# A change to a kernel

A Trainium2 kernel in raw Bass. Each change is traced through the code before it is run; then its result is given, and at the end why.

## The inputs

From the reference program:

~~~python
kernel_name = 'mk_xattn_ffn_d2_seqx_r4_824b05'
~~~

The reference program's inputs, by name, type and shape:

~~~text
x: float32 [16, 100, 256]
ctx_1024: float32 [16, 361, 256]
L0_xattn_Wq: float32 [256, 256]
L0_xattn_bq: float32 [256]
L0_xattn_Wk: float32 [256, 256]
L0_xattn_bk: float32 [256]
L0_xattn_Wv: float32 [256, 256]
L0_xattn_bv: float32 [256]
L0_xattn_Wo: float32 [256, 256]
L0_xattn_bo: float32 [256]
L0_ffn_gate_w: float32 [8, 256]
L0_ffn_expert_bias: float32 [8]
L0_ffn_w_up: float32 [8, 352, 256]
L0_ffn_w_down: float32 [8, 256, 352]
L0_ffn_shared_w_up: float32 [352, 256]
L0_ffn_shared_w_down: float32 [256, 352]
L1_xattn_W_q: float32 [256, 256]
L1_xattn_W_k: float32 [256, 256]
L1_xattn_W_v: float32 [256, 256]
L1_xattn_W_o: float32 [256, 256]
L1_ffn_weight: float32 [256, 256]
L1_ffn_bias: float32 [256]
~~~

## The kernel

This version passes the check below. Parts that the changes do not touch are left out, as marked.

~~~python
import concourse.bass as bass
from concourse import mybir
from contextlib import ExitStack
F32 = mybir.dt.float32
BF16 = mybir.dt.bfloat16
I32 = mybir.dt.int32
ALU = mybir.AluOpType
ACT = mybir.ActivationFunctionType
AX = mybir.AxisListType
BATCH, TOK, KEYS, DM = 16, 100, 361, 256
NH, HD = 16, 16
P = 128
KC = DM // P
HPC = P // HD
ROWS = NH * TOK
NT = -(-ROWS // P)
LAST_ROWS = ROWS - (NT - 1) * P
NG = -(-NT // 2)
KCH = [(c * P, min(P, KEYS - c * P)) for c in range(-(-KEYS // P))]
# ... lines 20 to 30 stand in the diff
NHC = len(HCH)
HPADDED = NHC * P
# ... lines 33 to 39 left out
PICKED = 1.0e30
TICKS = 4 * NG
# ... lines 42 to 47 stand in the diff
    def n(self, per_batch, more=0):
        return self.off * per_batch + more
class Step:
    def __init__(self, off):
        self.off = off
    def batch(self, lag):
        b = self.off - lag
        return Batch(b) if 0 <= b < BATCH else None
FIRST_STEP, LAST_STEP = -1, 18
def wait(eng, sem, value):
    if value > 0:
        eng.wait_ge(sem, value)
class Bank:
    def __init__(self, full, free, plan):
        self.full, self.free, self.plan = full, free, plan
    def before(self, step, use):
        n = 0
        for j in range(FIRST_STEP, step.off):
            n += sum(0 <= j - lag < BATCH for _, lag in self.plan)
        for u, lag in self.plan:
            if u == use:
                break
            n += 0 <= step.off - lag < BATCH
        return n
    def wait_free(self, eng, step, use):
        wait(eng, self.free, self.before(step, use))
    def wait_full(self, eng, step, use):
        wait(eng, self.full, self.before(step, use) + 1)
    def wait_read(self, eng, step, use):
        wait(eng, self.free, self.before(step, use) + 1)
def attention_ffn_kernel(nc, a, out):
    with ExitStack() as ctx:
        def sb(name, shape, dt=F32):
            return ctx.enter_context(nc.sbuf_tensor(name, shape, dt))
        def sem(name):
            return ctx.enter_context(nc.semaphore(name))
        WNAMES = ["wq0", "wk0", "wv0", "wo0", "wq1", "wk1", "wv1", "wo1"]
        W = {n: sb(n + "_sb", [P, KC, DM]) for n in WNAMES}
        bq0, bk0, bv0 = (sb(n + "_sb", [P, KC]) for n in ("bq0", "bk0", "bv0"))
        bo0, bff = (sb(n + "_sb", [TOK, DM]) for n in ("bo0", "bff"))
        ebias = sb("ebias_sb", [TOK, NE])
# ... lines 89 to 95 stand in the diff
        w_down = sb("w_down_sb", [P, NE, NHC, DM], BF16)
        sw_up = sb("sw_up_sb", [P, KC, HPADDED])
        sw_down = sb("sw_down_sb", [P, NHC, DM])
        w_ff_q = sb("w_ff_q", [P, KC, DM])
        X = [sb(f"Xin{q}", [TOK, DM]) for q in (0, 1)]
# ... lines 101 to 103 left out
        mv = sb("mv", [TOK, 4, 2])
        rstd = sb("rstd", [TOK, 4])
# ... lines 106 to 113 stand in the diff
        V1 = [sb(f"V1_{q}", [P, NKC, NH, VW]) for q in (0, 1)]
        KP, KS = sb("KP", [P, KC, KEYS]), sb("KS", [P, KC, KEYS])
# ... lines 116 to 122 stand in the diff
        V8 = sb("V8", [P, 2, TOPK_ROUNDS, 8])
        nb0 = sb("nb0", [P, NR])
        nb1 = sb("nb1", [P, NT])
        PT0, PT1 = sb("PT0", [P, NKC, ROWS]), sb("PT1", [P, NKC, ROWS])
# ... lines 127 to 141 left out
        XE = sb("XE", [TOK, NE, DM], BF16)
        XET = sb("XET", [P, NE, KC, TOK], BF16)
# ... lines 144 to 146 left out
        WQW.append(H2[:, :, :].rearrange("p c n -> p (c n)")[:, 0:2 * KC * DM].bitcast(F32))
        HS, HS2 = sb("HS", [P, NHC, TOK]), sb("HS2", [P, NHC, TOK])
        qs = sb("qs", [P, 3, 2 * NB])
# ... lines 150 to 158 stand in the diff
        zeroed = sem("zeroed")
        x_loaded, ctx_loaded, ctx1_loaded, stored = sem("x_loaded"), sem("ctx_loaded"), sem("ctx1_loaded"), sem("stored")
        moe_staged, moe_cast = sem("moe_staged"), sem("moe_cast")
        wff_loaded, wff_scaled, wff_rounded, wff_binade = sem("wff_loaded"), sem("wff_scaled"), sem("wff_rounded"), sem("wff_binade")
        wff_y, wff_full, wff_ready = sem("wff_y"), sem("wff_full"), sem("wff_ready")
        dve_chain, gp_chain = sem("dve_chain"), sem("gp_chain")
        sp_settled = sem("sp_settled")
        pe_settled, dve_settled, gp_settled = sem("pe_settled"), sem("dve_settled"), sem("gp_settled")
# ... lines 167 to 172 stand in the diff
        mv_ready = [sem(f"mv_ready{n}") for n in range(4)]
        xn_ready = [sem(f"xn_ready{n}") for n in range(4)]
        x1_ready, xb_ready, x3b_ready = sem("x1_ready"), sem("xb_ready"), sem("x3b_ready")
        qb0_ready, qb1_ready, k1_ready = sem("qb0_ready"), sem("qb1_ready"), sem("k1_ready")
        k1_swapped, q1_swapped = sem("k1_swapped"), sem("q1_swapped")
# ... lines 178 to 209 stand in the diff
            return NR - 1 if t == NT - 1 else t % (NR - 1)
        def r_of(t):
# ... lines 212 to 221 stand in the diff
                ("rope_c", rope_c), ("rope_s", rope_s)]
        N_LATE = len(LATE) + 3
        N_ZEROED = 1
        MOE_STAGES = 4
        EH = NE // 2
# ... lines 227 to 272 left out
            def settle():
                sp.sem_inc(sp_settled, 1)
# ... lines 275 to 338 left out
        def _(pe):
            def mm(o, l, r, start=True, stop=True):
                return nc.tensor.matmul(o, l, r, start=start, stop=stop)
            def settle():
                pe.sem_inc(pe_settled, 1)
            def project(rhs_of, lhs_of, o):
# ... lines 345 to 384 stand in the diff
                    last = nc.tensor.transpose(C[0:TOK, q * P:(q + 1) * P], CT[:, q, :], ident[:, :])
                last.then_inc(done, 1)
            def transposed(bank, ps, st, use, src, n=TOK):
                bank.wait_free(pe, st, use)
                for c in range(KC):
                    last = nc.tensor.transpose(ps[:, c * TOK:(c + 1) * TOK], src[:, c * P:(c + 1) * P], ident[0:n, 0:n])
                last.then_inc(bank.full, 1)
            def keys(bank, ps, st, use, w, m, cx):
                bank.wait_free(pe, st, use)
                return project(lambda c: cx[:, c, :], lambda c: W[w][:, c, m * P:(m + 1) * P], ps[:, 0:KEYS])
            def values(bank, ps, st, use, w, c, cx):
# ... lines 396 to 446 stand in the diff
                    if st.off == 1:
                        pe.wait_ge(moe_cast, MOE_STAGES)
# ... lines 449 to 451 left out
                for n, x in enumerate(UPS[u]):
                    e, h = x // NHC, x % NHC
                    last = project(lambda c: XET[:, e, c, :], lambda c: w_up[:, c, e, h * P:(h + 1) * P], PA[:, n * TOK:(n + 1) * TOK])
# ... lines 455 to 463 left out
            def work(st, k):
# ... lines 465 to 564 left out
                if tail:
# ... lines 566 to 568 left out
                    if k == 26:
                        B.wait_read(pe, st, "xqT")
                        B.wait_free(pe, st, "ff")
                        project(lambda c: w_ff_q[:, c, :], lambda c: XNT[3][:, c, :], PB[0:TOK, 0:DM]).then_inc(B.full, 1)
            def step(st):
                prep, att0, mid, att1, tail = (st.batch(x) for x in (-1, 0, 1, 2, 3))
                if st.off == 1:
# ... lines 576 to 622 stand in the diff
        @block.scalar
        def _(act):
            def read(bank, st, use, pairs, func=ACT.Copy):
                bank.wait_full(act, st, use)
                for n, (dst, src, bias) in enumerate(pairs):
                    last = nc.scalar.activation(dst, src, func if bias is None else ACT.Identity, **({} if bias is None else {"bias": bias}))
                last.then_inc(bank.free, 1)
            def read_tokens(bank, ps, st, use, dst, bias=None):
                if bias is None:
                    read(bank, st, use, [(dst[:, :, :], ps[:, 0:KC * TOK].rearrange("p (c n) -> p c n", c=KC), None)])
                else:
                    read(bank, st, use, [(dst[:, c, :], ps[:, c * TOK:(c + 1) * TOK], bias[:, c:c + 1]) for c in range(KC)])
# ... lines 635 to 648 stand in the diff
            def hidden_units(st, u):
                if u >= 2:
                    square(st, u - 2)
                n = len(UPS[u])
                wait(act, h_ready, st.batch(1).n(len(UPS), max(u - 2, 0)))
                read(A, st, f"up{u}", [(HR[u % 3][:, 0:n, :], PA[:, 0:n * TOK].rearrange("p (c n) -> p c n", c=n), None)], ACT.Relu)
            def work(st, k):
# ... lines 656 to 731 left out
                if st.off == 0 and k in (3, 7, 11, 15):
# ... lines 733 to 735 left out
                    if part < 2:
                        for c in range(KC):
                            last = nc.scalar.activation(w_up[:, c, es, 0:HID], stage_up[:, c], ACT.Copy)
                    else:
                        nc.scalar.activation(w_down[:, es, 0:2, :], stage_down[:, :, 0:2, :], ACT.Copy)
                        last = nc.scalar.activation(w_down[0:HCH[2][1], es, 2, :], stage_down[0:HCH[2][1], :, 2, :], ACT.Copy)
# ... lines 742 to 775 stand in the diff
        @block.vector
        def _(dve):
# ... lines 778 to 784 left out
            def settle():
                dve.sem_inc(dve_settled, 1)
# ... lines 787 to 799 left out
            def side(st, h):
# ... lines 801 to 865 left out
                if prep:
                    if h == 16:
                        dve.wait_ge(x_loaded, prep.n(16, 16))
# ... lines 869 to 879 stand in the diff
                        marks["w"] = link(nc.vector.tensor_reduce(qs[:, 0, :], WQW[0].rearrange("p (b k) -> p b k", k=BLK), AX.X, ALU.max,
                                                                  apply_absolute_value=True))
# ... lines 882 to 893 left out
            def gating(st, q):
# ... lines 895 to 915 left out
                if q == 51:
                    linked(marks["g"])
                    wait(dve, xe1_ready, mid.n(1))
                    nc.vector.scalar_tensor_tensor(gates[:, :], gmark[:, 0:NE], 0.5 * PICKED, gsc[:, :], ALU.is_ge, ALU.mult).then_inc(gates_ready, 1)
            def step(st):
                b = st.batch(0)
                for g in range(NG):
                    tiles = [t for t in (2 * g, 2 * g + 1) if t < NT]
                    for r in range(TOPK_ROUNDS):
# ... lines 925 to 935 stand in the diff
                                    settle()
# ... lines 937 to 947 left out
                        gating(st, 4 * k + 1)
# ... lines 949 to 956 stand in the diff
                                    settle()
# ... lines 958 to 960 left out
                                if r == 0:
                                    ins.then_inc(s0_read, 1)
# ... lines 963 to 982 left out
        def _(gp):
# ... lines 984 to 990 left out
            def settle():
                gp.sem_inc(gp_settled, 1)
            def layer_norm(b, x, n, free=None):
                gp.wait_ge(mv_ready[n], b.n(1, 1))
# ... lines 995 to 998 left out
                linked(m)
# ... lines 1000 to 1019 stand in the diff
                    if mid and k == 8:
# ... lines 1021 to 1040 stand in the diff
                            link(nc.gpsimd.tensor_tensor(KP[:, :, :], KP[:, :, :], rope_c[:, :].unsqueeze(1).to_broadcast([P, KC, KEYS]), ALU.mult))
                        if k == 26:
                            gp.wait_ge(q1_swapped, mid.n(32, 32))
                            c = rope_c[:, 0:TOK].unsqueeze(1).to_broadcast([P, KC, TOK])
                            s = rope_s[:, 0:TOK].unsqueeze(1).to_broadcast([P, KC, TOK])
                            link(nc.gpsimd.tensor_tensor(QR[:, 0], QR[:, 0], c, ALU.mult))
                            linked(link(nc.gpsimd.tensor_tensor(QR[:, 1], QR[:, 1], s, ALU.mult)))
# ... lines 1048 to 1057 stand in the diff
                            nc.gpsimd.tensor_tensor(HS2[:, :, :], HS[:, :, :], HS[:, :, :], ALU.mult).then_inc(hs_ready, 1)
                        if k == 13:
                            gp.wait_ge(gates_ready, mid.n(1, 1))
                            settle()
                            for e in range(EH, NE):
                                last = nc.gpsimd.tensor_scalar(XE[:, e, :], XN[1][:, :], gates[:, e:e + 1], 1.0, ALU.mult, ALU.mult)
                            last.then_inc(xe1_ready, 1)
# ... lines 1065 to 1068 left out
                    if tail:
# ... lines 1070 to 1077 left out
                        if k == 14 and att1:
                            gp.wait_ge(binade_ready, tail.n(1, 1))
# ... lines 1080 to 1082 left out
                    if prep:
                        if k == 9:
                            layer_norm(prep, X[prep.par][:, :], 0)
                        if k in (17, 23):
# ... lines 1087 to 1094 stand in the diff
                                gp.wait_ge(late_loaded, 16 * N_LATE)
                            nc.gpsimd.tensor_tensor(X[prep.par][:, :], X[prep.par][:, :], bo0[:, :], ALU.add).then_inc(xb_ready, 1)
                    if st.off == 0:
                        if k == 2:
                            gp.wait_ge(wff_scaled, 1)
                            scaled(WQW[0], P, KC * DM, WQW[0][:, :], wff_y)
                        if k == 5:
                            gp.wait_ge(wff_binade, 1)
                        if 5 <= k < 15:
                            on_grid(nc.gpsimd, link, linked, marks, WQW, P, KC * DM, wff_rounded, [k - 5])
                if chain[0]:
                    linked(chain[0])
                    gp.sem_clear(gp_chain)
                chain[0] = 0
# ... lines 1109 to 1117 stand in the diff
            nc.gpsimd.tensor_copy(ident16[:, :], ident[:, :]).then_inc(zeroed, 1)
            gp.wait_ge(zeroed, 1)
            run_steps(gp, step)
def _rope_tables():
# ... lines 1122 to 1124 left out
    angle = np.outer(np.arange(KEYS, dtype=np.float32), inv).astype(np.float32)
    d = np.arange(P) % HD
# ... lines 1127 to 1150 stand in the diff
    nc = bacc.Bacc("TRN2", target_bir_lowering=False, num_devices=1)
    aps = {k: nc.dram_tensor(f"in_{k}", v.shape, mybir.dt.from_np(v.dtype), kind="ExternalInput").ap() for k, v in data.items()}
# ... lines 1153 to 1156 left out
~~~

## The check

Each version is built for the chip and then run in the instruction-level simulator with its race detector on. The run must end, and the outputs must be finite and agree with the reference within bounds. A version can fail by a data race, a semaphore race, a deadlock, NaN or inf, wrong values, a read of memory that it has not written, or a refusal by the build. The simulator fills memory that was never written with NaN and refuses most reads of bytes that still belong to an earlier tile.

## Change 1, to the kernel above

~~~diff
--- before.py
+++ after.py
@@ -20,11 +20,13 @@
 NKC = len(KCH)
 KPAD = NKC * P
 VW = HD + 1
-HALF0 = HPC * TOK
-SEAM = HALF0 // P
-H0_COLS = (SEAM + 1) * P
-H1_PAD = HALF0 - SEAM * P
-H1_COLS = ROWS - SEAM * P
+HPG = 4
+NGR = NH // HPG
+GP = HPG * HD
+GROWS = HPG * TOK
+PIECES = GROWS // P
+REST = GROWS - PIECES * P
+HALF = 2 * PIECES
 TOPK_ROUNDS = 4
 NE, HID = 8, 352
 HCH = [(c * P, min(P, HID - c * P)) for c in range(-(-HID // P))]
@@ -42,6 +44,8 @@
 CG = 32
 PER_Q = P // CG
 NQ = NH // PER_Q
+QUADS = [(0, 4, 1, 5), (8, 12, 9, 13), (2, 6, 10, 14), (3, 7, 11, 15)]
+QUAD_OF_PAIR = {1: 0, 4: 1, 5: 2, 6: 3}
 class Batch:
     def __init__(self, off):
         self.off, self.par = off, off % 2
@@ -89,7 +93,7 @@
         gate_w = sb("gate_sb", [P, KC, NE])
         ident = sb("ident_sb", [P, P])
         ident16 = sb("ident16", [P, P], BF16)
-        headmask = sb("headmask_sb", [P, HPC])
+        headmask = sb("headmask_sb", [P, HPG + KC * NGR])
         rope_c, rope_s = sb("rope_c_sb", [P, KEYS]), sb("rope_s_sb", [P, KEYS])
         minus_half = sb("minus_half", [P, 1])
         w_up = sb("w_up_sb", [P, KC, NE, HPADDED], BF16)
@@ -106,8 +110,8 @@
         XN = [sb(f"XN{n}", [TOK, DM]) for n in range(4)]
         XNT = [sb(f"XNT{n}", [P, KC, TOK]) for n in range(4)]
         QT = sb("QT", [P, KC, TOK])
-        QB0 = [sb(f"QB0_{h}", [P, (H0_COLS, H1_COLS)[h]]) for h in (0, 1)]
-        QB1 = [sb(f"QB1_{h}", [P, (H0_COLS, H1_COLS)[h]]) for h in (0, 1)]
+        QB0, QB1 = sb("QB0", [P, KC, GROWS]), sb("QB1", [P, KC, GROWS])
+        QL0, QL1 = sb("QL0", [P, KC, NGR * REST]), sb("QL1", [P, KC, NGR * REST])
         K0 = [sb(f"K0_{q}", [P, KC, KEYS]) for q in (0, 1)]
         K1 = sb("K1", [P, KC, KEYS])
         V0 = [sb(f"V0_{q}", [P, NKC, NH, VW]) for q in (0, 1)]
@@ -116,7 +120,7 @@
         QR = sb("QR", [P, 2, KC, TOK])
         NR = 5
         R = [sb(f"R{n}", [P, KEYS]) for n in range(NR)]
-        E = [sb(f"E{n}", [P, KEYS]) for n in range(2)]
+        E = [sb(f"E{n}", [P, KEYS]) for n in range(4)]
         ER = [sb(f"ER{n}", [P, KEYS]) for n in range(2)]
         WT = [sb(f"WT{n}", [P, KPAD]) for n in range(2)]
         E1 = [sb(f"E1_{n}", [P, KPAD]) for n in range(2)]
@@ -150,9 +154,8 @@
         QW = [sb(f"QW{n}", [TOK, DM]) for n in range(4)]
         def pb(name):
             return ctx.enter_context(nc.psum_tensor(name, [P, 512], F32))
-        S0 = [pb("S0a"), pb("S0b")]
-        S1 = pb("S1")
-        TB = pb("TB")
+        S0 = ctx.enter_context(nc.psum_tensor("S0", [P, 2, 512], F32))
+        S1 = ctx.enter_context(nc.psum_tensor("S1", [P, 2, 512], F32))
         C0, C1 = pb("C0"), pb("C1")
         PA, PB = pb("PA"), pb("PB")
         early_loaded, late_loaded = sem("early_loaded"), sem("late_loaded")
@@ -167,6 +170,7 @@
         s0_full, v1_ready, s0_read, nb0_ready = sem("s0_full"), sem("v1_ready"), sem("s0_read"), sem("nb0_ready")
         r_ready, e0_ready, er_ready, w0_ready = sem("r_ready"), sem("e0_ready"), sem("er_ready"), sem("w0_ready")
         s1_full, nb1_ready, e1_ready = sem("s1_full"), sem("nb1_ready"), sem("e1_ready")
+        t0_full, pt0_ready, t1_full, pt1_ready = sem("t0_full"), sem("pt0_ready"), sem("t1_full"), sem("pt1_ready")
         c0_full, c1_full, cx0_ready, cx1_ready = sem("c0_full"), sem("c1_full"), sem("cx0_ready"), sem("cx1_ready")
         c_cleared = sem("c_cleared")
         ct0_ready, ct1_ready, c0_turned, c1_turned = sem("ct0_ready"), sem("ct1_ready"), sem("c0_turned"), sem("c1_turned")
@@ -178,32 +182,20 @@
         gates_ready = sem("gates_ready")
         xe0_ready, xe1_ready, hs_ready, h_ready = sem("xe0_ready"), sem("xe1_ready"), sem("hs_ready"), sem("h_ready")
         scale_ready, y_ready, binade_ready, xd_ready, x4_ready = sem("scale_ready"), sem("y_ready"), sem("binade_ready"), sem("xd_ready"), sem("x4_ready")
-        LAST_AT = 2
-        def pt0_of(k):
-            if k == LAST_AT:
-                return (NT - 1, 1)
-            return (k // 2 - 2, 0) if k % 2 and k > 3 else None
-        def pt1_of(k):
-            return k // 2 - 1 if k % 2 == 0 and 0 < k // 2 <= NT else None
-        plan_a, plan_b, plan_t = [], [], []
+        plan_a, plan_b = [], []
         plan_a += [("v1_0", 1), ("cx1T", 3), ("cx0T", 1), ("v1_1", 1), ("k1b", 1), ("xn1T", 1), ("sh_up", 1), ("v0_1", -1), ("q0", -1),
                    ("xeT0", 1)]
         plan_a += [(f"up{x}", 1) for x in range(len(UPS))] + [("k0a", -1), ("k0b", -1), ("xn2T", 1), ("q1", 1)]
         plan_b += [("k1a", 1), ("out1", 3), ("out0", 1), ("gate", 1), ("xn0T", -1), ("v1_2", 1), ("xeT1", 1), ("moe", 1),
                    ("v0_2", -1), ("v0_0", -1), ("xqT", 3), ("ff", 3)]
-        for k in range(TICKS):
-            if pt0_of(k):
-                plan_t.append((("pt0", pt0_of(k)[0]), pt0_of(k)[1]))
-            if pt1_of(k) is not None:
-                plan_t.append((("pt1", pt1_of(k)), 2))
         A = Bank(sem("bank_a_full"), sem("bank_a_read"), plan_a)
         B = Bank(sem("bank_b_full"), sem("bank_b_read"), plan_b)
-        T = Bank(sem("bank_t_full"), sem("bank_t_read"), plan_t)
         def rows_of(t):
             return LAST_ROWS if t == NT - 1 else P
-        def quads_of(t):
-            done = lambda u: (ROWS if u == NT - 1 else (u + 1) * P) // (PER_Q * TOK)
-            return range(done(t - 1) if t else 0, done(t))
+        def tiles_of(g):
+            return range(2 * g, min(2 * g + 2, NT))
+        def place_of(t):
+            return 2 * (t // HALF) + t % 2, t % HALF // 2
         def turned(C):
             return C[0:TOK, 0:NQ * P].rearrange("p (h d) -> p h d", h=NH)
         def turn(t):
@@ -212,10 +204,12 @@
             return R[turn(t)]
         def nb0_of(t):
             return nb0[0:rows_of(t), turn(t):turn(t) + 1]
-        def s1_bank(st, t):
-            return S1 if st.batch(0) or t % 2 == 0 else S0[0]
-        def alt(b, t):
-            return (b.par + t) % 2
+        def s1_banks(st, g):
+            return S1 if st.batch(0) or g % 2 == 0 else S0
+        def e1_of(st, t):
+            return E1[t % 2] if st.batch(0) or t // 2 % 2 == 0 else WT[t % 2]
+        def ebuf(b, t):
+            return (b.par + t // 2) % 2 * 2 + t % 2
         EARLY = [("wq0", W["wq0"]), ("wk0", W["wk0"]), ("wv0", W["wv0"]), ("bq0", bq0), ("bk0", bk0), ("ident", ident), ("headmask", headmask)]
         LATE = [("wo0", W["wo0"]), ("wq1", W["wq1"]), ("wk1", W["wk1"]), ("wv1", W["wv1"]),
                 ("wo1", W["wo1"]), ("bv0", bv0), ("bo0", bo0), ("bff", bff), ("ebias", ebias), ("gate", gate_w),
@@ -345,40 +339,89 @@
                 for c in range(KC):
                     last = mm(o, lhs_of(c), rhs_of(c), start=(c == 0), stop=(c == KC - 1))
                 return last
-            def scores(ps, QB, K, t):
-                n = rows_of(t)
-                if t < SEAM:
-                    parts = [0]
-                elif t == SEAM:
-                    parts = [0, 1]
+            def scores(ps, QB, QL, K, t):
+                if t == NT - 1:
+                    n = rows_of(t)
+                    for c in range(KC):
+                        last = mm(ps[0:n, 0:KEYS], QL[:, c, :], K[:, c, :], start=(c == 0), stop=(c == KC - 1))
+                    return last
+                grp, piece = place_of(t)
+                c, p0 = grp // 2, grp % 2 * GP
+                return mm(ps[0:P, 0:KEYS], QB[p0:p0 + GP, c, piece * P:(piece + 1) * P], K[p0:p0 + GP, c, :])
+            def scores0(b, g):
+                if g in (0, PIECES):
+                    pe.wait_ge(qb0_ready, b.n(KC, 2 if g else 1))
+                wait(pe, s0_read, b.n(NT, 2 * g))
+                wait(pe, e0_ready, b.n(NT, 2 * g))
+                wait(pe, pt0_ready, b.n(NG, g - 1))
+                for t in tiles_of(g):
+                    scores(S0[:, t % 2, :], QB0, QL0, K0[b.par], t).then_inc(s0_full, 1)
+            def transposes(ps, src_of, g, full):
+                for t in tiles_of(g):
+                    n = rows_of(t)
+                    if n != P:
+                        settle()
+                    for c in range(NKC):
+                        last = nc.tensor.transpose(ps[:, t % 2, c * P:c * P + n], src_of(t)[0:n, c * P:(c + 1) * P], ident[0:n, 0:n])
+                last.then_inc(full, 1)
+            def transposes0(st, g):
+                b, now = st.batch(0 if g < NG - 1 else 1), st.batch(0)
+                if b:
+                    if now:
+                        u = 2 * (g + 2 if g < NG - 1 else 1)
+                        pe.wait_ge(s0_read, now.n(NT, min(u, NT)))
+                        pe.wait_ge(e0_ready, now.n(NT, min(u, NT)))
+                    pe.wait_ge(w0_ready, b.n(NT, min(2 * g + 2, NT)))
+                    transposes(S0, lambda t: WT[t % 2], g, t0_full)
+            def transposes1(st, g):
+                b = st.batch(2)
+                pe.wait_ge(e1_ready, b.n(NT, min(2 * g + 2, NT)))
+                transposes(s1_banks(st, g), lambda t: e1_of(st, t), g, t1_full)
+            def weighted(b, g, C, PT, V, full):
+                q = QUAD_OF_PAIR[g]
+                for c, (_, kn) in enumerate(KCH):
+                    for j, h in enumerate(QUADS[q]):
+                        r0 = h // HPG * GROWS + h % HPG * TOK
+                        last = mm(C[j * CG:j * CG + VW, q * TOK:(q + 1) * TOK], V[b.par][0:kn, c, h, :],
+                                  PT[0:kn, c, r0:r0 + TOK], start=(c == 0), stop=(c == NKC - 1))
+                if q == NQ - 1:
+                    last.then_inc(full, 1)
+            def weighted0(st, g):
+                b = st.batch(0 if g < NG - 1 else 1)
+                if b and g in QUAD_OF_PAIR:
+                    if QUAD_OF_PAIR[g] == 0:
+                        wait(pe, cx0_ready, b.n(1))
+                        if not st.batch(1):
+                            B.wait_read(pe, Step(st.off - 1), "v0_0")
+                            B.wait_read(pe, Step(st.off - 1), "v0_2")
+                            A.wait_read(pe, Step(st.off - 1), "v0_1")
+                    pe.wait_ge(pt0_ready, b.n(NG, g + 1))
+                    weighted(b, g, C0, PT0, V0, c0_full)
+            def weighted1(st, g):
+                b = st.batch(2)
+                if g in QUAD_OF_PAIR:
+                    if QUAD_OF_PAIR[g] == 0:
+                        wait(pe, cx1_ready, b.n(1))
+                        if not st.batch(1):
+                            A.wait_read(pe, Step(st.off - 1), "v1_1")
+                            B.wait_read(pe, Step(st.off - 1), "v1_2")
+                    pe.wait_ge(pt1_ready, b.n(NG, g + 1))
+                    weighted(b, g, C1, PT1, V1, c1_full)
+            def scores1(st, g):
+                b = st.batch(2)
+                if g in (0, PIECES):
+                    pe.wait_ge(qb1_ready, b.n(KC, 2 if g else 1))
+                    pe.wait_ge(k1_ready, b.n(KC, 2 if g else 1))
+                if st.batch(0):
+                    wait(pe, pt1_ready, b.n(NG, g))
                 else:
-                    parts = [1]
-                for h in parts:
-                    r0 = t * P - (SEAM * P if h else 0)
-                    last = mm(ps[0:n, 0:KEYS], QB[h][:, r0:r0 + n], K[:, h, :], start=(h == parts[0]), stop=(h == parts[-1]))
-                return last
-            def scores0(b, t):
-                if t in (0, SEAM):
-                    pe.wait_ge(qb0_ready, b.n(KC, 2 if t else 1))
-                wait(pe, e0_ready, b.n(NT, t - 1))
-                wait(pe, s0_read, b.n(NT, t - 1))
-                scores(S0[alt(b, t)], QB0, K0[b.par], t).then_inc(s0_full, 1)
-            def transposes(st, use, src, n):
-                T.wait_free(pe, st, use)
-                if n != P:
-                    settle()
-                for c in range(NKC):
-                    last = nc.tensor.transpose(TB[:, c * P:c * P + n], src[0:n, c * P:(c + 1) * P], ident[0:n, 0:n])
-                last.then_inc(T.full, 1)
-            def weighted(b, t, C, PT, V, full):
-                for q in quads_of(t):
-                    for c, (_, kn) in enumerate(KCH):
-                        for j in range(PER_Q):
-                            h = q * PER_Q + j
-                            last = mm(C[j * CG:j * CG + VW, q * TOK:(q + 1) * TOK], V[b.par][0:kn, c, h, :],
-                                      PT[0:kn, c, h * TOK:(h + 1) * TOK], start=(c == 0), stop=(c == NKC - 1))
-                if t == NT - 1:
-                    last.then_inc(full, 1)
+                    wait(pe, pt1_ready, b.n(NG, max(g - 1, 0)))
+                    if g == 1 and st.batch(1):
+                        pe.wait_ge(pt0_ready, NG * BATCH)
+                ps = s1_banks(st, g)
+                for t in tiles_of(g):
+                    last = scores(ps[:, t % 2, :], QB1, QL1, K1, t)
+                last.then_inc(s1_full, 1)
             def turn_back(b, C, CT, ready, done):
                 pe.wait_ge(ready, b.n(1, 1))
                 for q in range(NQ):
@@ -396,51 +439,6 @@
                 bank.wait_free(pe, st, use)
                 k0, kn = KCH[c]
                 return project(lambda k: W[w][:, k, :], lambda k: cx[:, k, k0:k0 + kn], ps[0:kn, 0:DM])
-            def transposes0(st, k):
-                t, lag = pt0_of(k)
-                b = st.batch(lag)
-                if b:
-                    pe.wait_ge(w0_ready, b.n(NT, t + 1))
-                    transposes(st, ("pt0", t), WT[alt(b, t)], rows_of(t))
-            def weighted0(st, k):
-                if k == 0:
-                    t, b, s = NT - 2, st.batch(1), Step(st.off - 1)
-                else:
-                    (t, lag), s = pt0_of(k if k == LAST_AT else k - 1), st
-                    b = st.batch(lag)
-                if b:
-                    if 0 in quads_of(t):
-                        wait(pe, cx0_ready, b.n(1))
-                    if t == 0:
-                        if not st.batch(1):
-                            B.wait_read(pe, Step(st.off - 1), "v0_0")
-                            B.wait_read(pe, Step(st.off - 1), "v0_2")
-                            A.wait_read(pe, Step(st.off - 1), "v0_1")
-                    T.wait_read(pe, s, ("pt0", t))
-                    weighted(b, t, C0, PT0, V0, c0_full)
-            def weighted1(st, t):
-                b = st.batch(2)
-                if b:
-                    if 0 in quads_of(t):
-                        wait(pe, cx1_ready, b.n(1))
-                    if t == 0:
-                        if not st.batch(1):
-                            A.wait_read(pe, Step(st.off - 1), "v1_1")
-                            B.wait_read(pe, Step(st.off - 1), "v1_2")
-                    T.wait_read(pe, st, ("pt1", t))
-                    weighted(b, t, C1, PT1, V1, c1_full)
-            def scores1(st, t):
-                b = st.batch(2)
-                if t in (0, SEAM):
-                    pe.wait_ge(qb1_ready, b.n(KC, 2 if t else 1))
-                    pe.wait_ge(k1_ready, b.n(KC, 2 if t else 1))
-                if st.batch(0):
-                    wait(pe, e1_ready, b.n(NT, t))
-                else:
-                    wait(pe, e1_ready, b.n(NT, max(t - 1, 0)))
-                    if t == 1 and st.batch(1):
-                        pe.wait_ge(e0_ready, NT * BATCH)
-                scores(s1_bank(st, t), QB1, K1, t).then_inc(s1_full, 1)
             def expert_up(st, u):
                 if u == 0:
                     A.wait_read(pe, st, "xeT0")
@@ -576,47 +574,46 @@
                     pe.wait_ge(wff_rounded, 1)
                     for kc in range(KC):
                         for m in range(KC):
-                            last = nc.tensor.transpose(S1[:, (kc * KC + m) * P:(kc * KC + m + 1) * P],
+                            last = nc.tensor.transpose(S1[:, 0, (kc * KC + m) * P:(kc * KC + m + 1) * P],
                                                        WQW[3][:, m * DM + kc * P:m * DM + (kc + 1) * P], ident[:, :])
                     last.then_inc(wff_full, 1)
                 if st.off == 2:
                     pe.wait_ge(wff_ready, 1)
                 for k in range(TICKS):
-                    if k % 4 in (2, 3):
-                        t = 2 * (k // 4 + 1) + k % 4 - 2
-                        if k // 4 == NG - 1:
-                            t -= 2 * NG
-                            if prep:
-                                A.wait_read(pe, st, "k0b")
-                                scores0(prep, t)
-                        elif att0 and t < NT:
-                            scores0(att0, t)
+                    g, r = k // 4, k % 4
+                    if att1 and r == 0 and att0:
+                        scores1(st, g)
+                    if att1 and r == 0 and not att0:
+                        for x in ((0, 1) if g == 0 else (g + 1,)):
+                            if x < NG:
+                                scores1(st, x)
                     if mid and k == FIRST_UP:
                         expert_up(st, 0)
                     work(st, k)
-                    if k % 2 == 0 and k not in (LAST_AT, 4):
-                        weighted0(st, k)
                     if mid and FIRST_UP <= k < FIRST_UP + len(UPS) - 1:
                         expert_up(st, k - FIRST_UP + 1)
-                    if att1 and k % 2 == 0 and not att0:
-                        if k // 2 < NT:
-                            scores1(st, k // 2)
-                        if k >= 4:
-                            weighted1(st, k // 2 - 2)
-                    if pt0_of(k):
-                        transposes0(st, k)
-                    if att1 and att0 and k == LAST_AT:
-                        scores1(st, k // 2)
-                    if att1 and pt1_of(k) is not None:
-                        t = pt1_of(k)
-                        pe.wait_ge(e1_ready, att1.n(NT, t + 1))
-                        transposes(st, ("pt1", t), E1[alt(att1, t)], rows_of(t))
-                    if k % 2 == 1 and k >= 3 and (att0 or k == TICKS - 1):
-                        weighted1(st, (k - 3) // 2)
-                    if k == LAST_AT:
-                        weighted0(st, k)
-                    elif att1 and k % 2 == 0 and k // 2 < NT and att0:
-                        scores1(st, k // 2)
+                    if r == 1:
+                        transposes0(st, g - 1 if g else NG - 1)
+                    if r == 2:
+                        if att1:
+                            transposes1(st, g)
+                        if g == NG - 1 and prep:
+                            A.wait_read(pe, st, "k0b")
+                            scores0(prep, 0)
+                        if g < NG - 1 and att0:
+                            scores0(att0, g + 1)
+                    if k == 2:
+                        weighted0(st, NG - 1)
+                    if r == 3 and g:
+                        weighted0(st, g - 1)
+                    if att1 and att0 and k > 4 and r == 0:
+                        weighted1(st, g - 1)
+                    if att1 and not att0 and r == 1 and g > 1:
+                        weighted1(st, g - 2)
+                    if att1 and k == TICKS - 1:
+                        if not att0:
+                            weighted1(st, NG - 2)
+                        weighted1(st, NG - 1)
             pe.wait_ge(zeroed, N_ZEROED)
             pe.wait_ge(c_cleared, 1)
             run_steps(pe, step)
@@ -635,14 +632,37 @@
             def read_values(bank, ps, st, use, V, c):
                 kn = KCH[c][1]
                 read(bank, st, use, [(V[0:kn, c, :, 0:HD], ps[0:kn, 0:DM].rearrange("p (h d) -> p h d", h=NH), None)])
-            def read_weights(st, use, PT, t):
-                n = rows_of(t)
-                read(T, st, use, [(PT[:, :, t * P:t * P + n], TB[:, 0:KPAD].rearrange("p (c n) -> p c n", c=NKC)[:, :, 0:n], None)])
+            def read_weights(ps, PT, g):
+                src = ps[:, :, 0:KPAD].rearrange("p t (c n) -> p t c n", c=NKC)
+                if g == NG - 1:
+                    dst = PT[:, :, :].rearrange("p c (g r) -> p c g r", g=NGR)[:, :, :, PIECES * P:GROWS]
+                    src = src[:, 0, :, 0:LAST_ROWS].rearrange("p c (g r) -> p c g r", g=NGR)
+                else:
+                    grp, piece = place_of(2 * g)
+                    dst = PT[:, :, :].rearrange("p c (g r) -> p g c r", g=NGR)[:, grp:grp + 2, :, piece * P:(piece + 1) * P]
+                return nc.scalar.activation(dst, src, ACT.Copy)
+            def read_weights0(st, g):
+                b = st.batch(0 if g < NG - 1 else 1)
+                if b:
+                    act.wait_ge(t0_full, b.n(NG, g + 1))
+                    read_weights(S0, PT0, g).then_inc(pt0_ready, 1)
+            def read_weights1(st, g):
+                act.wait_ge(t1_full, st.batch(2).n(NG, g + 1))
+                read_weights(s1_banks(st, g), PT1, g).then_inc(pt1_ready, 1)
+            def exp1(st, g):
+                b = st.batch(2)
+                act.wait_ge(nb1_ready, b.n(NG, g + 1))
+                if not st.batch(0):
+                    wait(act, t1_full, b.n(NG, g - 1))
+                for t in tiles_of(g):
+                    n = rows_of(t)
+                    nc.scalar.activation(e1_of(st, t)[0:n, 0:KEYS], s1_banks(st, g)[0:n, t % 2, 0:KEYS], ACT.Exp,
+                                         bias=nb1[0:n, t:t + 1]).then_inc(e1_ready, 1)
             def exp_rest(b, t):
                 n = rows_of(t)
                 act.wait_ge(r_ready, b.n(NT, t + 1))
-                wait(act, w0_ready, b.n(NT, t - 1))
-                nc.scalar.activation(ER[alt(b, t)][0:n, :], r_of(t)[0:n, :], ACT.Exp, bias=nb0_of(t)).then_inc(er_ready, 1)
+                wait(act, w0_ready, b.n(NT, max(t - 1, 0)))
+                nc.scalar.activation(ER[t % 2][0:n, :], r_of(t)[0:n, :], ACT.Exp, bias=nb0_of(t)).then_inc(er_ready, 1)
             def square(st, u):
                 A.wait_read(act, st, f"up{u}")
                 nc.scalar.activation(H2[:, UPS[u][0]:UPS[u][-1] + 1, :], HR[u % 3][:, 0:len(UPS[u]), :], ACT.Square).then_inc(h_ready, 1)
@@ -742,34 +762,42 @@
                     last.then_inc(moe_cast, 1)
                 if st.off == 1 and k == 1:
                     act.wait_ge(wff_full, 1)
-                    nc.scalar.activation(w_ff_q[:, :, :], S1[:, 0:KC * DM].rearrange("p (c n) -> p c n", c=KC), ACT.Copy).then_inc(wff_ready, 1)
+                    nc.scalar.activation(w_ff_q[:, :, :], S1[:, 0, 0:KC * DM].rearrange("p (c n) -> p c n", c=KC), ACT.Copy).then_inc(wff_ready, 1)
             def exp_all(b, t):
-                n, q = rows_of(t), alt(b, t)
+                n, g = rows_of(t), t // 2
                 act.wait_ge(nb0_ready, b.n(NT, t + 1))
                 act.wait_ge(s0_read, b.n(NT, t + 1))
-                wait(act, w0_ready, b.n(NT, t - 1))
-                nc.scalar.activation(E[q][0:n, :], S0[q][0:n, 0:KEYS], ACT.Exp, bias=nb0_of(t)).then_inc(e0_ready, 1)
+                wait(act, w0_ready, b.n(NT, 2 * g - 2 if g > 1 else g - 1))
+                nc.scalar.activation(E[ebuf(b, t)][0:n, :], S0[0:n, t % 2, 0:KEYS], ACT.Exp, bias=nb0_of(t)).then_inc(e0_ready, 1)
             def step(st):
                 prep, att0, mid, att1, tail = (st.batch(x) for x in (-1, 0, 1, 2, 3))
                 if st.off == 0:
                     act.wait_ge(late_loaded, 16 * N_LATE)
                 for k in range(TICKS):
-                    if k == 0 and mid:
-                        exp_rest(mid, NT - 1)
-                    if k >= 4 and k % 4 < 2 and att0:
-                        exp_rest(att0, 2 * (k // 4 - 1) + k % 4)
-                    if k % 4 in (1, 2) and att0 and 2 * (k // 4) + k % 4 - 1 < NT:
-                        exp_all(att0, 2 * (k // 4) + k % 4 - 1)
+                    g, r = k // 4, k % 4
+                    if r == 0:
+                        if g == 0 and mid:
+                            exp_rest(mid, NT - 1)
+                        if g and att0:
+                            for t in tiles_of(g - 1):
+                                exp_rest(att0, t)
+                    if r == 1 and att0:
+                        for t in tiles_of(g):
+                            exp_all(att0, t)
+                    if r == 2 and att1:
+                        exp1(st, g)
                     work(st, k)
-                    if pt0_of(k) and st.batch(pt0_of(k)[1]):
-                        read_weights(st, ("pt0", pt0_of(k)[0]), PT0, pt0_of(k)[0])
-                    if att1 and pt1_of(k) is not None:
-                        read_weights(st, ("pt1", pt1_of(k)), PT1, pt1_of(k))
-                    if att1 and k % 2 == 1 and k // 2 < NT:
-                        t = k // 2
-                        n, q = rows_of(t), alt(att1, t)
-                        act.wait_ge(nb1_ready, att1.n(NT, t + 1))
-                        nc.scalar.activation(E1[q][0:n, 0:KEYS], s1_bank(st, t)[0:n, 0:KEYS], ACT.Exp, bias=nb1[0:n, t:t + 1]).then_inc(e1_ready, 1)
+                    if k == 1:
+                        read_weights0(st, NG - 1)
+                    if r == 2 and g:
+                        read_weights0(st, g - 1)
+                    if r == 3 and att1:
+                        if att0:
+                            read_weights1(st, g)
+                        elif g:
+                            read_weights1(st, g - 1)
+                        if g == NG - 1 and not att0:
+                            read_weights1(st, g)
             act.wait_ge(zeroed, N_ZEROED)
             act.wait_ge(early_loaded, 16 * len(EARLY))
             run_steps(act, step)
@@ -869,11 +897,11 @@
                         layer_stats(X[prep.par][:, :], 0)
                     if h == 17:
                         layer_mv(0)
-                if att1 and h % 4 == 3 and h // 4 < NT:
-                    t = h // 4
-                    n = rows_of(t)
-                    dve.wait_ge(s1_full, att1.n(NT, t + 1))
-                    nc.vector.tensor_reduce(nb1[0:n, t:t + 1], s1_bank(st, t)[0:n, 0:KEYS], AX.X, ALU.max, negate=True).then_inc(nb1_ready, 1)
+                if att1 and h % 8 == 2:
+                    g = h // 8
+                    n, m = rows_of(2 * g), len(tiles_of(g))
+                    dve.wait_ge(s1_full, att1.n(NG, g + 1))
+                    nc.vector.tensor_reduce(nb1[0:n, 2 * g:2 * g + m], s1_banks(st, g)[0:n, 0:m, 0:KEYS], AX.X, ALU.max, negate=True).then_inc(nb1_ready, 1)
                 if st.off == 0:
                     if h == 2:
                         dve.wait_ge(wff_loaded, 16)
@@ -925,11 +953,11 @@
                         k = 4 * g + r
                         if b:
                             for t in tiles:
-                                n, q = rows_of(t), alt(b, t)
-                                src = S0[q][0:n, 0:KEYS] if r == 0 else r_of(t)[0:n, :]
+                                n, q = rows_of(t), t % 2
+                                src = S0[0:n, q, 0:KEYS] if r == 0 else r_of(t)[0:n, :]
                                 if r == 0:
                                     dve.wait_ge(s0_full, b.n(NT, t + 1))
-                                    wait(dve, nb0_ready, b.n(NT, t - 1))
+                                    wait(dve, nb0_ready, b.n(NT, max(t - 1, 0)))
                                     settle()
                                 elif r == 1:
                                     dve.wait_ge(s0_read, b.n(NT, t + 1))
@@ -949,8 +977,8 @@
                         side(st, 2 * k)
                         if b:
                             for t in tiles:
-                                n, q = rows_of(t), alt(b, t)
-                                src = S0[q][0:n, 0:KEYS] if r == 0 else r_of(t)[0:n, :]
+                                n, q = rows_of(t), t % 2
+                                src = S0[0:n, q, 0:KEYS] if r == 0 else r_of(t)[0:n, :]
                                 if r == 0:
                                     dve.wait_ge(v1_ready, b.n(NT, t + 1))
                                     wait(dve, er_ready, b.n(NT, t - 3))
@@ -1000,20 +1028,23 @@
                 if free:
                     wait(gp, free[0], free[1])
                 nc.gpsimd.tensor_scalar(XN[n][:, :], x, mv[:, n, 0:1], rstd[:, n:n + 1], ALU.subtract, ALU.mult).then_inc(xn_ready[n], 1)
-            def by_head(QB, h, q, ready):
-                c0 = H1_PAD if h else 0
-                nc.gpsimd.tensor_tensor(QB[h][:, c0:c0 + HPC * TOK].rearrange("p (h n) -> p h n", h=HPC), q.unsqueeze(1).to_broadcast([P, HPC, TOK]),
-                                        headmask[:, :].unsqueeze(2).to_broadcast([P, HPC, TOK]), ALU.mult).then_inc(ready, 1)
+            def by_head(QB, c, q):
+                return nc.gpsimd.tensor_tensor(QB[:, c, :].rearrange("p (h n) -> p h n", h=HPG), q.unsqueeze(1).to_broadcast([P, HPG, TOK]),
+                                               headmask[:, 0:HPG].unsqueeze(2).to_broadcast([P, HPG, TOK]), ALU.mult)
+            def rest_rows(QL, c, q):
+                m0 = HPG + c * NGR
+                return nc.gpsimd.tensor_tensor(QL[:, c, :].rearrange("p (g r) -> p g r", g=NGR),
+                                               q[:, TOK - REST:TOK].unsqueeze(1).to_broadcast([P, NGR, REST]),
+                                               headmask[:, m0:m0 + NGR].unsqueeze(2).to_broadcast([P, NGR, REST]), ALU.mult)
             def scaled(dst, n, cols, src, ready):
                 inv = qs[0:n, 2, 0:cols // BLK].unsqueeze(2).to_broadcast([n, cols // BLK, BLK])
                 nc.gpsimd.tensor_tensor(dst[:, :].rearrange("p (b k) -> p b k", k=BLK), src.rearrange("p (b k) -> p b k", k=BLK),
                                         inv, ALU.mult).then_inc(ready, 1)
-            def difference(b, t, use_step):
-                n, q = rows_of(t), alt(b, t)
+            def difference(b, t):
+                n, q = rows_of(t), t % 2
                 gp.wait_ge(er_ready, b.n(NT, t + 1))
-                if t >= 2:
-                    T.wait_full(gp, use_step, ("pt0", t - 2))
-                nc.gpsimd.tensor_tensor(WT[q][0:n, 0:KEYS], E[q][0:n, :], ER[q][0:n, :], ALU.subtract).then_inc(w0_ready, 1)
+                wait(gp, t0_full, b.n(NG, t // 2))
+                nc.gpsimd.tensor_tensor(WT[q][0:n, 0:KEYS], E[ebuf(b, t)][0:n, :], ER[q][0:n, :], ALU.subtract).then_inc(w0_ready, 1)
             def step(st):
                 prep, att0, mid, att1, tail = (st.batch(x) for x in (-1, 0, 1, 2, 3))
                 for k in range(TICKS):
@@ -1021,20 +1052,16 @@
                         layer_norm(mid, X1[:, :], 1, (xe1_ready, mid.n(1)))
                     if k % 4 == 0 and att0:
                         for t in range(k // 4 * 2, min(k // 4 * 2 + 2, NT)):
-                            n, q = rows_of(t), alt(att0, t)
+                            n, q = rows_of(t), t % 2
                             gp.wait_ge(v1_ready, att0.n(NT, t + 1))
                             wait(gp, er_ready, att0.n(NT, t - 3))
                             settle()
                             nc.gpsimd.tensor_scalar(nb0_of(t), V8[0:n, q, 0, 0:1], -1.0, 1.0, ALU.mult, ALU.mult).then_inc(nb0_ready, 1)
                     if k == 0 and mid:
-                        difference(mid, NT - 1, Step(st.off - 1))
-                    if k >= 4 and k % 4 < 2 and att0:
-                        t = 2 * (k // 4 - 1) + k % 4
-                        if t == 0 and mid:
-                            T.wait_full(gp, Step(st.off - 1), ("pt0", NT - 2))
-                        if t == 1 and mid:
-                            T.wait_full(gp, st, ("pt0", NT - 1))
-                        difference(att0, t, st)
+                        difference(mid, NT - 1)
+                    if k and k % 4 == 0 and att0:
+                        for t in tiles_of(k // 4 - 1):
+                            difference(att0, t)
                     if mid:
                         if k == 11:
                             gp.wait_ge(k1_swapped, mid.n(32, 32))
@@ -1048,10 +1075,11 @@
                             linked(link(nc.gpsimd.tensor_tensor(QR[:, 0], QR[:, 0], QR[:, 1], ALU.add)))
                         if k == 26:
                             if att1:
-                                gp.wait_ge(s1_full, att1.n(NT, NT))
+                                gp.wait_ge(s1_full, att1.n(NG, NG))
                             linked(chain[0])
                             for h in range(KC):
-                                by_head(QB1, h, QR[:, 0, h, :], qb1_ready)
+                                rest_rows(QL1, h, QR[:, 0, h, :])
+                                by_head(QB1, h, QR[:, 0, h, :]).then_inc(qb1_ready, 1)
                                 nc.gpsimd.tensor_tensor(K1[:, h, :], KP[:, h, :], KS[:, h, :], ALU.add).then_inc(k1_ready, 1)
                         if k == 11:
                             A.wait_read(gp, st, "sh_up")
@@ -1087,8 +1115,11 @@
                             h = (k - 17) // 6
                             A.wait_read(gp, st, "q0")
                             if att0:
-                                gp.wait_ge(s0_full, att0.n(NT, (SEAM + 1, NT)[h]))
-                            by_head(QB0, h, QT[:, h, :], qb0_ready)
+                                gp.wait_ge(s0_full, att0.n(NT, (HALF, NT)[h]))
+                            if h:
+                                for c in range(KC):
+                                    rest_rows(QL0, c, QT[:, c, :])
+                            by_head(QB0, h, QT[:, h, :]).then_inc(qb0_ready, 1)
                         if k == 15:
                             gp.wait_ge(xn_ready[0], prep.n(1, 1))
                             if st.off == FIRST_STEP:
@@ -1109,9 +1140,7 @@
             ms = [(w_up[:, c, :, HID:HPADDED], 0.0) for c in range(KC)]
             ms += [(sw_up[:, :, HID:HPADDED], 0.0), (minus_half[:, :], -0.5), (gbias[:, :], GONE), (gkeys[:, :], GONE)]
             for q in (0, 1):
-                QB = (QB0, QB1)[q]
-                ms += [(QB[0][:, HALF0:H0_COLS], 0.0), (QB[1][:, 0:H1_PAD], 0.0),
-                       (WT[q][:, KEYS:KPAD], 0.0), (E1[q][:, KEYS:KPAD], 0.0), (V0[q][:, :, :, HD], 1.0), (V1[q][:, :, :, HD], 1.0)]
+                ms += [(WT[q][:, KEYS:KPAD], 0.0), (E1[q][:, KEYS:KPAD], 0.0), (V0[q][:, :, :, HD], 1.0), (V1[q][:, :, :, HD], 1.0)]
             for dst, value in ms:
                 nc.gpsimd.memset(dst, value)
             gp.wait_ge(early_loaded, 16 * len(EARLY))
@@ -1127,24 +1156,32 @@
     c = np.cos(angle).astype(np.float32).T[d // 2]
     s = np.sin(angle).astype(np.float32).T[d // 2] * np.where(d % 2 == 0, -1.0, 1.0).astype(np.float32)[:, None]
     return np.ascontiguousarray(c), np.ascontiguousarray(s.astype(np.float32))
+def _masks():
+    import numpy as np
+    p = np.arange(P)
+    own = p[:, None] // HD % HPG == np.arange(HPG)[None]
+    last = p[:, None] // HD % HPG == PIECES
+    rest = [last & (np.arange(NGR)[None] == 2 * c + p[:, None] // GP) for c in range(KC)]
+    return np.where(np.concatenate([own] + rest, axis=1), np.float32(HD ** -0.5), np.float32(0.0)).astype(np.float32)
 def kernel(**inputs):
     import numpy as np
     import concourse.bacc as bacc
     from concourse.bass_utils import run_bass_kernel_spmd
     g = {k: np.asarray(v) for k, v in inputs.items()}
     cols = lambda v: v.reshape(KC, P).T
+    order = [h * HD + d for quad in QUADS for h in quad for d in range(HD)]
     rope_c, rope_s = _rope_tables()
     data = {
         "x": g["x"], "ctxT": g["ctx_1024"].transpose(0, 2, 1),
-        "wq0": g["L0_xattn_Wq"].T, "wk0": g["L0_xattn_Wk"].T, "wv0": g["L0_xattn_Wv"].T, "wo0": g["L0_xattn_Wo"].T,
-        "bq0": cols(g["L0_xattn_bq"]), "bk0": cols(g["L0_xattn_bk"]), "bv0": cols(g["L0_xattn_bv"]), "bo0": np.broadcast_to(g["L0_xattn_bo"][None], (TOK, DM)),
+        "wq0": g["L0_xattn_Wq"].T, "wk0": g["L0_xattn_Wk"].T, "wv0": g["L0_xattn_Wv"].T, "wo0": g["L0_xattn_Wo"].T[order],
+        "bq0": cols(g["L0_xattn_bq"]), "bk0": cols(g["L0_xattn_bk"]), "bv0": cols(g["L0_xattn_bv"][order]), "bo0": np.broadcast_to(g["L0_xattn_bo"][None], (TOK, DM)),
         "gate": g["L0_ffn_gate_w"].T, "ebias": np.broadcast_to(g["L0_ffn_expert_bias"][None], (TOK, NE)),
         "w_up": g["L0_ffn_w_up"].transpose(2, 0, 1), "w_down": g["L0_ffn_w_down"].transpose(0, 2, 1),
         "sw_up": g["L0_ffn_shared_w_up"].T, "sw_down": g["L0_ffn_shared_w_down"].T,
         "wq1": g["L1_xattn_W_q"].T, "wk1": g["L1_xattn_W_k"].T,
-        "wv1": g["L1_xattn_W_v"].T, "wo1": g["L1_xattn_W_o"].T, "w_ff": g["L1_ffn_weight"], "bff": np.broadcast_to(g["L1_ffn_bias"][None], (TOK, DM)),
+        "wv1": g["L1_xattn_W_v"].T, "wo1": g["L1_xattn_W_o"].T[order], "w_ff": g["L1_ffn_weight"], "bff": np.broadcast_to(g["L1_ffn_bias"][None], (TOK, DM)),
         "ident": np.eye(P, dtype=np.float32),
-        "headmask": np.where(np.arange(P)[:, None] // HD == np.arange(HPC)[None], np.float32(HD ** -0.5), np.float32(0.0)).astype(np.float32),
+        "headmask": _masks(),
         "rope_c": rope_c, "rope_s": rope_s,
     }
     data = {k: np.ascontiguousarray(v) for k, v in data.items()}
~~~

### Trace

1. Diff in order.
 - Constants: HPG=4, NGR=4, GP=64, GROWS=400, PIECES=3, REST=16, HALF=6. Unchanged: NT=13, LAST_ROWS=64, NG=7, TICKS=28.
 - QUADS and QUAD_OF_PAIR are new; headmask grows to 4+8=12 columns.
 - QB0/QB1 become [P,2,400]; QL0/QL1 [P,2,64] are new; E grows from 2 to 4 buffers.
 - PSUM: S0 and S1 become [P,2,512]; TB and bank T go.
 - Semaphores t0_full, pt0_ready, t1_full, pt1_ready are added.
 - Helpers: tiles_of, place_of, s1_banks, e1_of, ebuf.
 - PE: scores, transposes, weighted and the step schedule are rewritten by pair g. ACT: read_weights, exp1, exp_all and its schedule. DVE: S0 indexing, one nb1 reduce per pair. GpSimd: by_head, rest_rows, difference; the padding memsets of QB go.
 - Host: _masks, and `[order]` on wo0, wo1 and bv0.

2. PSUM and layout. S0 and S1 take two 2 KiB banks each, C0, C1, PA, PB one each: 8 of 8. `place_of`: t=0 gives (0,0), t=5 gives (1,2), t=6 gives (2,0), t=11 gives (3,2). Tiles 0..11 cover rows 0..383 of each 400-row group, and tile 12 covers 4×16=64 rows. Rows 384..399 are local head 3, tokens 84..99. `last` selects `p // HD % HPG == 3`, and rest_rows reads `q[:, TOK - REST:TOK]`, so both agree. The mask width 4+4+4=12 matches headmask.

3. Matmul operands: even tiles contract partitions 0..63, odd ones 64..127. Could two row tiles hit one bank, which the Trainium skill's PSUM page says the hardware does not arbitrate? The output is `S0[:, t % 2, :]`, so even and odd tiles write separate banks. Closed.

4. PT mapping. For g=0, the destination view is [P,2,3,128] with groups 0:2 and piece 0; the source is [P,2,3,128]. For g=6, both sides are [P,3,4,16]. Transposes write columns c*128..c*128+63 for n=64, exactly the ones read. Key padding 361..383 of WT and E1 is still memset. Quad readiness: after pair 1 rows 0..255 of groups 0 and 1 exist, so heads 0,1,4,5 are complete (quad 0). Pair 4 completes 8,9,12,13; pair 5 completes 10,14, with 2,6 done at pair 2; pair 6 finishes 3,7,11,15. Host `order` follows the same quads. Consistent.

5. S0 reuse in the steady state. transposes0(g) waits s0_read and e0_ready through pair g+1, then overwrites S0. scores0(b,g') waits `pt0_ready, b.n(NG, g - 1)`. For g'=2 that is 7b+1, so pair 0 has been read out; for g'=1 it is 7b, pair 6 of the previous batch, transposed at k=1 just before scores0 at k=2. For g'=0 it is 7b-1, pair 5, transposed at k=25 before k=26. Each awaited transpose precedes the wait on PE. No cycle in this part.

6. E, ER and WT reuse. ebuf uses set (par+g)%2. At g=2, exp_all waits w0_ready 13b+2, pair 0. At g=0 it waits 13b-1, tile 11 of the previous batch, which held that set; at g=1, 13b, tile 12. ER at t=0 waits 13b, tile 12; at t=3, count 2, tile 1. `difference` waits t0_full 7b + t//2, the preceding pair in WT. The counts fit.

7. S1 with att0 present. scores1(g) at k=4g waits pt1_ready 7b+g, pairs before g. The nb1 reduce runs at h=8g+2 (k=4g+1), exp1 at k=4g+2, transposes1 at k=4g+2, read_weights1 at k=4g+3. E1 is rewritten only after ACT itself waited t1_full for the previous pair. Ordered.

8. QB and QL refills. by_head c=0 waits s0_full for HALF=6 tiles (0..5 use c=0); c=1 and QL0 wait all 13. QB1 and QL1 wait `s1_full, att1.n(NG, NG)`. scores0 and scores1 wait the second increment at g=3, ahead of the QL read at g=6. These close.

9. The drain steps, where batch(0) is None. First such step is st.off=16: att0=None, mid=batch(1)=Batch 15, att1=Batch 14. Does the moved-up issue of scores1 keep its waits satisfiable? At k=0, g=0, r=0, PE runs
 `for x in ((0, 1) if g == 0 else (g + 1,)):` → scores1(st,0), then scores1(st,1).
 In scores1(st,1), `st.batch(0)` is None, so the else branch applies: `wait(pe, pt1_ready, b.n(NG, max(g - 1, 0)))` is 14*7+0=98, reached by batches 0..13. Then `if g == 1 and st.batch(1): pe.wait_ge(pt0_ready, NG * BATCH)`, and batch(1) is Batch 15, so PE waits for pt0_ready ≥ 112.

10. Who makes 112? `read_weights0` increments pt0_ready once per pair. For a batch b, pairs 0..5 are read at step off=b (`r == 2 and g`), while pair 6 uses `st.batch(0 if g < NG - 1 else 1)`, so it is read at step off=b+1, ACT k=1. Before step 16 the total is 15*7+6=111. The 112th is step 16, ACT k=1: `act.wait_ge(t0_full, b.n(NG, g + 1))` = 15*7+7 = 112.

11. Who makes t0_full 112? Only `transposes0(st, NG-1)` for Batch 15, called on PE under `if r == 1:` with g=0, thus at k=1 of step 16. PE stands at k=0 of the same step inside scores1(st,1), on a wait that precedes that call in its own stream. PE waits for ACT, ACT waits for PE's later instruction. Could t0_full reach 112 otherwise? Its only printed increment is in transposes0, and no earlier step transposes pair 6 of Batch 15: at step 15, k=1 handles Batch 14. Is Batch perhaps falsy? The printed class has only `__init__` and `n`, so the object is truthy. The cycle holds on every schedule.

12. The removed version of this place waited on `e0_ready` NT*BATCH and issued scores1(st,1) at k=2; the new count instead names work that follows. Steps 17 and 18 are not reached. The left-out `work` and `run_steps` lines would have to issue the transposes ahead of k=0 to matter; nothing printed does so.

13. Weighing: steps -1 to 15 show no race or wrong value in the printed lines, and the operands look legal to build. The stop at step 16 is certain: PE at pt0_ready 111 of 112, ACT at t0_full 111 of 112, with the other engines piling up behind. Forecast: a deadlock in the drain of the pipeline, before any result comparison.

Verdict before the run: it deadlocks (chance of passing: 3 in 100).

### Result

The version deadlocked.

~~~text
DeadlockException: Deadlock detected!
simulate(): machine quiescent with 23 timeline(s) still parked — deadlock:
  core 0 I-11670: parked on SemWait { wait: SyncWait { sync_type: semaphore, id: 172, ant_name: Some("bank_a_full"), wait_mode: sem_ge_imm, wait_value: Some(288), wait_reg: None }, receive_overhead_ns: 8 }
  core 0 I-17341: parked on SemWait { wait: SyncWait { sync_type: semaphore, id: 145, ant_name: Some("c1_turned"), wait_mode: sem_ge_imm, wait_value: Some(14), wait_reg: None }, receive_overhead_ns: 7 }
[cut]
~~~

## Trying a fix

Steps 9 to 11 found this; c1_turned 14 belongs to Batch 13, the tail of step 16. The lookahead itself is the slip: at k=4g it also awaits pair g-1, which ACT reads at k=4g+3. Each pair must be scored at its own k=4g.

~~~diff
--- before.py
+++ after.py
@@ -582,10 +582,6 @@
                 for k in range(TICKS):
                     g, r = k // 4, k % 4
-                    if att1 and r == 0 and att0:
+                    if att1 and r == 0:
                         scores1(st, g)
-                    if att1 and r == 0 and not att0:
-                        for x in ((0, 1) if g == 0 else (g + 1,)):
-                            if x < NG:
-                                scores1(st, x)
                     if mid and k == FIRST_UP:
                         expert_up(st, 0)
~~~

scores1(st, 1) now runs at k=4, after transposes0 at k=1, so pt0_ready can reach 112. Later drain pairs await pair g-2, read by ACT at k=4g-1. nb1, exp1 and transposes1 still follow at k=4g+1 and k=4g+2. No count or buffer changes. The main risk is a fault in the drain or in left-out work that the deadlock hid, including wrong values never compared so far. Chance of passing: 85 in 100.

The patched version passed the check.

The run confirms that scoring each pair at its own k = 4g ends the deadlock. The patch moved pairs 2 to 6 as well as pair 1, so the run does not test the move of pair 1 alone; a chip run was not made. The patch cures the fault and gives up the drain's lookahead. "Each pair must be scored at its own k=4g" is too strong: for pair 1, any place after `transposes0` at k = 1 meets the `pt0_ready` wait. Tying `c1_turned` to step 16's tail rests on left-out lines.

## Why change 1 failed

A wait must not stand in an engine's stream ahead of an instruction that its count depends on. The rule follows from the code, and the Trainium skill's TensorE page states that matmuls keep program order and only LDWEIGHTS is pulled ahead, so a chip would hang too (not run). Before the change, this place waited on `e0_ready` NT × BATCH, all of which is produced by step 15.

The trace in hindsight. The forecast of a deadlock was right, and the numbers in steps 9 to 11 recount correctly.

Step 13 says "ACT at t0_full 111 of 112". The `t0_full` value is right, but the place is likely false. The awaited `bank_a_full` 288 is the first bank A use of step 16 if `len(UPS)` is 5 (287 uses precede it). That read is likely ACT's, in `work(st, k)`, which ACT runs before `read_weights0` at k = 1.

Step 12 left `work` and `run_steps` open; the deadlock and the passing run are consistent with nothing there issuing the transposes early. The trace did not look at the lookahead for later pairs: from g = 1 on, `scores1(st, g + 1)` at k = 4g also awaited a read that ACT makes at k = 4g + 3, behind its work of four ticks. Whether that alone deadlocks rests on the left-out work, and no run tested it. Step 3's "even tiles contract partitions 0..63" is false for tile 12: `QL[:, c, :]` and `K[:, c, :]` give it all 128 partitions. It writes bank 0, as the even tiles do, but only after the waits of `scores0` or `scores1` for earlier reads of that bank. The patched version's pass contradicts nothing else in steps 2 to 8.

To carry over. When a change moves work earlier in an engine's stream or swaps the semaphore it waits on, recount the wait in the pipeline's drain steps, and check that no increment it needs hangs on a later instruction of that same stream.
